# AdaLN block kernel: start-up and modulation work moved from the Vector engine to ScalarE and GpSimd, with a separate gate scratch buffer

A Trainium2 kernel in raw Bass, reviewed for correctness before it was run.

## The reference

~~~python
import numpy as np
import jax
import jax.numpy as jnp
def _softmax(x, axis=-1):
    return jax.nn.softmax(x, axis=axis)
def _gelu(x):
    return jax.nn.gelu(x, approximate=True)
def _silu(x):
    return jax.nn.silu(x)
def _sigmoid(x):
    return jax.nn.sigmoid(x)
def _layernorm(x, axis=-1, eps=1e-05):
    m = jnp.mean(x, axis=axis, keepdims=True)
    v = jnp.var(x, axis=axis, keepdims=True)
    return (x - m) / jnp.sqrt(v + eps)
def _scatter_add(tgt, idx, src, axis=0):
    return tgt.at[idx].add(src)
def _segment_sum(src, seg, n):
    return jax.ops.segment_sum(src, seg, n)
kernel_name = 'mk_adaln_d1_jaxref_r8_9634cd'
def setup_inputs(seed: int=0):
    np.random.seed(seed)
    _w = jnp.asarray
    def _L0_attn_setup():
        import jax, jax.numpy as jnp
        import numpy as np
        HIDDEN = 256
        NUM_HEADS = 16
        HEAD_DIM = 128
        WINDOW_SIZE = 64
        NUM_GLOBAL = 16
        SCALING = HEAD_DIM ** (-0.5)
        def _sliding_mask(q_len: int, kv_len: int) -> jnp.ndarray:
            q_pos = jnp.arange(q_len)[:, None]
            kv_pos = jnp.arange(kv_len)[None, :]
            half_window = WINDOW_SIZE // 2
            local = jnp.abs(q_pos - kv_pos) < half_window
            glob = (q_pos < NUM_GLOBAL) | (kv_pos < NUM_GLOBAL)
            mask = local | glob
            return jnp.where(mask, 0.0, -jnp.inf).astype(jnp.float32)
        key = jax.random.key(seed)
        ks = jax.random.split(key, 5)
        std = HIDDEN ** (-0.5)
        hidden_states = jax.random.normal(ks[0], (1, 512, HIDDEN), dtype=jnp.float32)
        Wq = jax.random.normal(ks[1], (HIDDEN, NUM_HEADS * HEAD_DIM), dtype=jnp.float32) * std
        Wk = jax.random.normal(ks[2], (HIDDEN, NUM_HEADS * HEAD_DIM), dtype=jnp.float32) * std
        Wv = jax.random.normal(ks[3], (HIDDEN, NUM_HEADS * HEAD_DIM), dtype=jnp.float32) * std
        Wo = jax.random.normal(ks[4], (NUM_HEADS * HEAD_DIM, HIDDEN), dtype=jnp.float32) * std
        return {'hidden_states': hidden_states, 'Wq': Wq, 'Wk': Wk, 'Wv': Wv, 'Wo': Wo}
    _L0_attn_in = _L0_attn_setup()
    def _L0_ffn_setup():
        import jax, jax.numpy as jnp
        import numpy as np
        DIM_IN = 256
        DIM_HIDDEN = 1024
        key = jax.random.key(seed)
        k_x, k_g, k_u, k_d = jax.random.split(key, 4)
        s_in = 1.0 / np.sqrt(DIM_IN)
        s_hid = 1.0 / np.sqrt(DIM_HIDDEN)
        x = jax.random.normal(k_x, (4, 256, DIM_IN), dtype=jnp.float32)
        w_gate = jax.random.uniform(k_g, (DIM_HIDDEN, DIM_IN), jnp.float32, -s_in, s_in)
        w_up = jax.random.uniform(k_u, (DIM_HIDDEN, DIM_IN), jnp.float32, -s_in, s_in)
        w_down = jax.random.uniform(k_d, (DIM_IN, DIM_HIDDEN), jnp.float32, -s_hid, s_hid)
        return {'x': x, 'w_gate': w_gate, 'w_up': w_up, 'w_down': w_down}
    _L0_ffn_in = _L0_ffn_setup()
    _L0_c = _w((lambda *s: np.random.randn(*s).astype(np.float32) * 0.05)(4, 256))
    _L0_wmod = _w((lambda *s: np.random.randn(*s).astype(np.float32) * 0.05)(256, 6 * 256) * 256 ** (-0.5))
    _d = {'L0_attn_hidden_states': _L0_attn_in['hidden_states'], 'L0_attn_Wq': _L0_attn_in['Wq'], 'L0_attn_Wk': _L0_attn_in['Wk'], 'L0_attn_Wv': _L0_attn_in['Wv'], 'L0_attn_Wo': _L0_attn_in['Wo'], 'L0_ffn_w_gate': _L0_ffn_in['w_gate'], 'L0_ffn_w_up': _L0_ffn_in['w_up'], 'L0_ffn_w_down': _L0_ffn_in['w_down'], 'L0_c': _L0_c, 'L0_wmod': _L0_wmod}
    _x0 = _d['L0_attn_hidden_states']
    _d['L0_attn_hidden_states'] = jax.random.normal(jax.random.fold_in(jax.random.key(seed), 1), (4, 256, 256), dtype=_x0.dtype)
    del _x0
    return _d
def reference(L0_attn_hidden_states, L0_attn_Wq, L0_attn_Wk, L0_attn_Wv, L0_attn_Wo, L0_ffn_w_gate, L0_ffn_w_up, L0_ffn_w_down, L0_c, L0_wmod):
    def _L0_attn_ref(hidden_states, Wq, Wk, Wv, Wo):
        import jax, jax.numpy as jnp
        import numpy as np
        HIDDEN = 256
        NUM_HEADS = 16
        HEAD_DIM = 128
        WINDOW_SIZE = 64
        NUM_GLOBAL = 16
        SCALING = HEAD_DIM ** (-0.5)
        def _sliding_mask(q_len: int, kv_len: int) -> jnp.ndarray:
            q_pos = jnp.arange(q_len)[:, None]
            kv_pos = jnp.arange(kv_len)[None, :]
            half_window = WINDOW_SIZE // 2
            local = jnp.abs(q_pos - kv_pos) < half_window
            glob = (q_pos < NUM_GLOBAL) | (kv_pos < NUM_GLOBAL)
            mask = local | glob
            return jnp.where(mask, 0.0, -jnp.inf).astype(jnp.float32)
        bsz, q_len, _ = hidden_states.shape
        q = (hidden_states @ Wq).reshape(bsz, q_len, NUM_HEADS, HEAD_DIM).transpose(0, 2, 1, 3)
        k = (hidden_states @ Wk).reshape(bsz, q_len, NUM_HEADS, HEAD_DIM).transpose(0, 2, 1, 3)
        v = (hidden_states @ Wv).reshape(bsz, q_len, NUM_HEADS, HEAD_DIM).transpose(0, 2, 1, 3)
        mask = _sliding_mask(q_len, q_len)[None, None]
        scores = jnp.einsum('bhqd,bhkd->bhqk', q, k) * SCALING + mask
        attn = jax.nn.softmax(scores.astype(jnp.float32), axis=-1).astype(q.dtype)
        out = jnp.einsum('bhqk,bhkd->bhqd', attn, v)
        out = out.transpose(0, 2, 1, 3).reshape(bsz, q_len, NUM_HEADS * HEAD_DIM)
        return out @ Wo
    def _L0_ffn_ref(x, w_gate, w_up, w_down):
        import jax, jax.numpy as jnp
        import numpy as np
        DIM_IN = 256
        DIM_HIDDEN = 1024
        gate = jnp.einsum('bsd,hd->bsh', x, w_gate)
        up = jnp.einsum('bsd,hd->bsh', x, w_up)
        gated = jax.nn.silu(gate) * up
        return jnp.einsum('bsh,dh->bsd', gated, w_down)
    x = L0_attn_hidden_states
    mod = (_silu(L0_c) @ L0_wmod).reshape(L0_c.shape[0], 6, 1, -1)
    sa, ca, ga, sb, cb, gb = (mod[:, 0], mod[:, 1], mod[:, 2], mod[:, 3], mod[:, 4], mod[:, 5])
    ga = (2 * (ga >= 0) - 1) * jnp.maximum(jnp.abs(ga), 0.25)
    gb = (2 * (gb >= 0) - 1) * jnp.maximum(jnp.abs(gb), 0.25)
    h = _layernorm(x, axis=-1) * (1 + ca) + sa
    x = x + ga * _L0_attn_ref(h, L0_attn_Wq, L0_attn_Wk, L0_attn_Wv, L0_attn_Wo)
    h = _layernorm(x, axis=-1) * (1 + cb) + sb
    x = x + gb * _L0_ffn_ref(h, L0_ffn_w_gate, L0_ffn_w_up, L0_ffn_w_down)
    return x
_drawn_inputs = setup_inputs
def setup_inputs(seed=0):
    import zlib
    import numpy as np
    out = dict(_drawn_inputs(seed))
    spreads = {}
    factors = {}
    for name, (base, spread) in spreads.items():
        noise = np.random.default_rng([zlib.crc32(name.encode()), seed]).standard_normal(out[name].shape)
        drawn = base * np.exp(spread * noise) if base else spread * noise
        out[name] = jnp.asarray(drawn.astype(out[name].dtype))
    for name, factor in factors.items():
        out[name] = (out[name] * factor).astype(out[name].dtype)
    return out
~~~

## The kernel before

This version passed the check below.

Parts that the change does not touch are left out, as marked.

~~~python
import concourse.bass as bass
from concourse import mybir
from contextlib import ExitStack
F32 = mybir.dt.float32
F32R = mybir.dt.float32r
I32 = mybir.dt.int32
ALU = mybir.AluOpType
ACT = mybir.ActivationFunctionType
B, S, D = 4, 256, 256
H, DH = 16, 128
F = 1024
P = 128
KT = D // P
NT = B * S // P
HALF = B * S // 2
GLOBAL = 16
WINDOW = 32
SCALE = DH ** -0.5
EPS = 1e-5
MASKED = -1e30
GATE_MIN = 0.25
ROOT_GUESS = float(0x5F3759DF)
REACH = P + GLOBAL + WINDOW
FAR = REACH - P
PAIRS = H // 2
UNITS = 2 * B
CHUNKS = 6
NM = F // P
GROUPS = NM // 2
SLOTS = 12
FFN_W = 3 * KT * F
FFN_STEP = FFN_W // PAIRS
FFN_PARTS = 3
def chunks_of(i, first_pair, last_pair):
    if last_pair:
        return ([i] if i < CHUNKS else []), 0
    return ([0], [1, 2], [3], [4, 5])[i % 4], (0 if first_pair and i < 4 else 1)
def token_order():
    return list(range(GLOBAL, GLOBAL + P)) + list(range(GLOBAL)) + list(range(GLOBAL + P, S))
PAIR_W = 2 * 2 * KT * DH + KT * 2 * DH + 2 * D
def adaln_block_kernel(nc, x, wattn, wffn, cT, wmod, mask, identity, out):
    ctx = ExitStack()
    with ctx:
        def sb(name, shape, dt=F32):
            return ctx.enter_context(nc.sbuf_tensor(name, shape, dt))
        def sem(name):
            return ctx.enter_context(nc.semaphore(name))
        x_sb = sb("x_sb", [P, NT, D])
        cT_sb = sb("cT_sb", [P, KT, B])
        wmod_sb = sb("wmod_sb", [P, KT, 6 * D])
        mask_sb = sb("mask_sb", [P, REACH + S])
        ident = sb("ident", [P, P])
        silu_c = sb("silu_c", [P, 3, KT * B])
        mod_rows = sb("mod_rows", [B, 6 * D])
        modT = sb("modT", [P, 4, KT, B])
        gates_bc = sb("gates_bc", [P, B, 2, D])
        stats = sb("stats", [P, NT, 6])
        mv = sb("mv", [P, NT, 2])
        root = sb("root", [P, 5, NT])
        haff = sb("haff", [P, 2, KT, S])
        hT = [sb(f"hT_{n}", [P, KT, B * S], F32R) for n in ("hi", "lo")]
        wqk_raw = sb("wqk_raw", [P, 2, 2 * KT * DH])
        wv_raw = sb("wv_raw", [P, KT, 2 * DH])
        wo_raw = sb("wo_raw", [P, 2, D])
        wqk = [sb(f"wqk_{n}", [P, 2, 2, KT, DH], F32R) for n in ("hi", "lo")]
        wv_s = [sb(f"wv_{n}", [P, KT, 2 * DH], F32R) for n in ("hi", "lo")]
        wo_s = [sb(f"wo_{n}", [P, 2, D], F32R) for n in ("hi", "lo")]
        wffn_raw = sb("wffn_raw", [P, FFN_STEP])
# ... lines 69 to 77 left out
        turn = sb("turn", [P, 1])
        acc = sb("acc", [P, NT, D])
        tanh_g = wmod_sb[:, 0, 0:2 * HALF].rearrange("p (r n) -> p r n", r=2)
        gated = wmod_sb[:, 1, 0:2 * HALF].rearrange("p (r n) -> p r n", r=2)
        def z_rows(layer, t):
            if layer == 0:
                return acc[:, t, :]
            return wmod_sb[:, t // 2 % 2, 2 * HALF + t % 2 * D:2 * HALF + (t % 2 + 1) * D]
        def gated_slot(part, g):
# ... lines 87 to 90 left out
        bank = [ctx.enter_context(nc.psum_tensor(f"bank{i}", [P, 512], F32)) for i in range(8)]
        proj_bank, score_bank = bank[0:3], bank[3:5]
        pT_bank, oT_bank, out_bank = bank[5], bank[6], bank[7]
        zT_bank = [[bank[3], bank[4], bank[5], bank[6]], [bank[0]] * B]
        gu_banks = ((bank[1], bank[2]), (bank[3], bank[4]))
        down_bank = [(bank[5], 0), (bank[5], D), (bank[6], 0), (bank[6], D),
                     (bank[7], 0), (bank[7], D), (bank[5], 0), (bank[6], 0)]
        gates_dram = nc.dram_tensor("gates_scratch", [B, 2 * D], F32).ap()
# ... lines 99 to 114 left out
        haff_ready = sem("haff_ready")
        hT_hi, hT_ready = sem("hT_hi"), sem("hT_ready")
        zeros, acc_zero = sem("zeros"), sem("acc_zero")
        wqk_split, wv_split, wo_split = sem("wqk_split"), sem("wv_split"), sem("wo_split")
# ... lines 119 to 132 left out
        def halves(pe, psum, a, b, first, last):
            (a_hi, a_lo), (b_hi, b_lo) = a, b
            pe.matmul(psum, a_hi, b_hi, start=first, stop=False)
            pe.matmul(psum, a_hi, b_lo, start=False, stop=False)
            return pe.matmul(psum, a_lo, b_hi, start=False, stop=last)
        @block.sync
        def _(sp):
            def load_x(half):
                tiles = slice(4 * half, 4 * half + 4)
                sp.dma_start(x_sb[:, tiles, :], x[:, tiles, :]).then_inc(x_in[half], 16)
            def load(pair, raw, start, width, arrived):
                sp.dma_start(raw, wattn[:, bass.ds(pair * PAIR_W + start, width)]).then_inc(arrived, 16)
            def load_qk(pair):
                load(pair, wqk_raw[:, :, :].rearrange("p a n -> p (a n)"), 0, 4 * KT * DH, wqk_in)
            def load_v(pair):
                load(pair, wv_raw[:, :, :].rearrange("p a n -> p (a n)"), 4 * KT * DH, 2 * KT * DH, wv_in)
            def load_o(pair):
                load(pair, wo_raw[:, :, :].rearrange("p a n -> p (a n)"), 6 * KT * DH, 2 * D, wo_in)
            def load_ffn(pair):
                sp.dma_start(wffn_raw[:, :], wffn[:, bass.ds(pair * FFN_STEP, FFN_STEP)]).then_inc(wffn_in, 16)
            load_x(0)
            load_qk(0)
            load_x(1)
            load_v(0)
            load_o(0)
            load_ffn(0)
            with sp.Fori(1, PAIRS) as pair:
                sp.wait_ge(wqk_split, 2 * pair)
                load_qk(pair)
                sp.wait_ge(wv_split, pair)
                load_v(pair)
                sp.wait_ge(wo_split, pair)
                load_o(pair)
                sp.wait_ge(wffn_split, FFN_PARTS * pair)
                load_ffn(pair)
            for t in range(NT):
                sp.wait_ge(y_ready, t + 1)
                sp.dma_start(out[:, t, :], acc[:, t, :]).then_inc(y_out, 16)
            sp.wait_ge(y_out, NT * 16)
        @block.gpsimd
        def _(pool):
            per_pair = 4 + FFN_PARTS
            def split_step(raw, hi, lo, done, count):
                pool.tensor_scalar(hi, raw, 1.0, 1.0, ALU.mult, ALU.mult).then_inc(chain_p, 1)
                pool.wait_ge(chain_p, count)
                pool.tensor_tensor(lo, raw, f(hi), ALU.subtract).then_inc(done, 1)
            def split_qk(pair, head, count):
                split_step(wqk_raw[:, head, :],
# ... lines 181 to 186 left out
            def split_ffn(pair, part, count):
                w = FFN_STEP // FFN_PARTS
                raw = wffn_raw[:, part * w:(part + 1) * w]
                hi = wffn_s[0][:, bass.ds(pair * FFN_STEP + part * w, w)]
                lo = wffn_s[1][:, bass.ds(pair * FFN_STEP + part * w, w)]
                pool.tensor_copy(hi, raw).then_inc(chain_p, 1)
                pool.wait_ge(chain_p, count)
                pool.tensor_tensor(lo, raw, f(hi), ALU.subtract).then_inc(wffn_split, 1)
            def normalise(n, i):
                pool.wait_ge(rinv_ready, n + 1)
                r = i % 2
                pool.tensor_tensor(prob[:, r, 0, 0:REACH], prob[:, r, 0, 0:REACH],
                                   rinv[:, r, 0:1].broadcast_to([P, REACH]), ALU.mult)
                pool.tensor_scalar(prob[:, r, 1, :], prob[:, r, 1, :], rinv[:, r, 1:2], 1.0,
                                   ALU.mult, ALU.mult).then_inc(softmax_ready, 1)
            pool.memset(prob[:, :, 0, REACH:S], 0.0)
            for part in range(2):
                last = pool.memset(f(pT[part][:, 1, REACH:S]), 0.0)
            last.then_inc(zeros, 1)
            pool.wait_ge(wqk_in, 16)
            split_qk(0, 0, 1)
            split_qk(0, 1, 2)
            pool.wait_ge(wv_in, 16)
            split_v(0, 3)
            pool.wait_ge(zT_ready, B)
            pool.memset(acc[:, :, :], 0.0).then_inc(acc_zero, 1)
            def after_attention(b):
                pool.wait_ge(gates_in, 16)
                pool.wait_ge(outp_added, B * (PAIRS - 1) + b + 1)
                tiles = slice(2 * b, 2 * b + 2)
                g = gates_bc[:, b:b + 1, 0, :].broadcast_to([P, 2, D])
                pool.tensor_tensor(acc[:, tiles, :], acc[:, tiles, :], g, ALU.mult).then_inc(chain_g, 1)
                grown[0] += 1
                pool.wait_ge(chain_g, grown[0])
                pool.tensor_tensor(x_sb[:, tiles, :], x_sb[:, tiles, :], acc[:, tiles, :], ALU.add)\
                    .then_inc(x2_ready, 1)
            grown = [0]
            def pair_of_heads(pair, last_pair):
                base = pair * per_pair + 3
                first_chunk = 12 * pair
                done = 0
                ffn_steps = (1, 2, 6) if last_pair else (1, 6, 7)
                for i in range(UNITS):
                    if i == 1:
                        pool.wait_ge(wffn_in, 16 * (pair + 1))
                    if i == 2 and not last_pair:
                        pool.wait_ge(wqk_in, 16 * (pair + 2))
                        pool.wait_ge(chunk_ready, first_chunk + CHUNKS + 2)
                    if i == 3:
                        pool.wait_ge(wo_in, 16 * (pair + 1))
                        if not (isinstance(pair, int) and pair == 0):
                            pool.wait_ge(outp_ready, B * pair)
                    if i == 4 and not last_pair:
                        pool.wait_ge(chunk_ready, first_chunk + CHUNKS + 4)
                    if i == 5 and not last_pair:
                        pool.wait_ge(wv_in, 16 * (pair + 2))
                        pool.wait_ge(chunk_ready, first_chunk + 2 * CHUNKS)
                    normalise(UNITS * pair + i, i)
                    done += 1
                    if i == 2 and not last_pair:
                        split_qk(pair + 1, 0, base + done)
                    elif i == 3:
                        split_o(pair, base + done)
                    elif i == 4 and not last_pair:
                        split_qk(pair + 1, 1, base + done)
                    elif i == 5 and not last_pair:
                        split_v(pair + 1, base + done)
                    elif i in ffn_steps:
                        split_ffn(pair, ffn_steps.index(i), base + done)
                    else:
                        done -= 1
                    if last_pair and i == 4:
                        after_attention(0)
            pair_of_heads(0, False)
            with pool.Fori(1, PAIRS - 1) as pair:
                pair_of_heads(pair, False)
            pair_of_heads(PAIRS - 1, True)
            after_attention(1)
            after_attention(2)
            for g in range(B * GROUPS):
                pool.wait_ge(gated_hi, g + 1)
                pool.tensor_tensor(gated_slot(1, g), gated[:, g % 2, :], f(gated_slot(0, g)), ALU.subtract)\
                    .then_inc(gated_lo, 1)
                if g == 1:
                    after_attention(3)
        @block.tensor
        def _(pe):
            sc = silu_c[:, 2, :].rearrange("p (k b) -> p k b", b=B)
            def modulation_T(ps):
                pe.wait_ge(wmod_in[0], 16)
                for q in range(2):
                    for m in range(KT):
                        at = (q * KT + m) * B
                        for k in range(KT):
                            last = pe.matmul(ps[:, at:at + B], wmod_sb[:, k, q * D + m * P:q * D + (m + 1) * P],
                                             sc[:, k, :], start=(k == 0), stop=(k == KT - 1))
                last.then_inc(modT_psum, 1)
            def modulation(third, ps):
                pe.wait_ge(wmod_in[1], 16)
                for k in range(KT):
                    last = pe.matmul(ps[0:B, :], sc[:, k, :], wmod_sb[:, k, third * 2 * D:(third + 1) * 2 * D],
                                     start=(k == 0), stop=(k == KT - 1))
                last.then_inc(mod_psum, 1)
            def transpose_modulation(ps):
                for q in range(2):
                    for m in range(KT):
                        col = (3 + q) * D + m * P
                        at = (q * KT + m) * B
                        last = pe.transpose(ps[:, at:at + B], mod_rows[:, col:col + P], ident[0:B, 0:B])
                last.then_inc(modT_psum, 1)
            def transpose_rows(layer, b):
                pe.wait_ge(z_ready, B * layer + b + 1)
                for k in range(KT):
                    for t in range(2):
                        last = pe.transpose(zT_bank[layer][b][:, k * S + t * P:k * S + (t + 1) * P],
                                            z_rows(layer, 2 * b + t)[:, k * P:(k + 1) * P], ident[:, :])
                last.then_inc(zT_ready, 1)
            pe.wait_ge(silu_ready, 1)
            modulation_T(bank[7])
# ... lines 306 to 356 left out
            def attend(n, c0, i):
                half, head, b = i // 4, i % 2, i // 2 % 2
                pe.wait_ge(chunk_lo, c0 + CHUNKS)
                pe.wait_ge(pT_lo, n + 1)
                if not (isinstance(n, int) and n < 1):
# ... lines 362 to 368 left out
            def project_out(u, n_done, pair, i):
# ... lines 370 to 380 left out
                last.then_inc(outp_ready, 1)
            pe.wait_ge(hT_ready, 2)
            for i in range(CHUNKS):
                chunk(i, weights_for(0, i), 0, i)
                if i == 4:
                    pe.wait_ge(mod_copied, 1)
                if i in (3, 4):
                    transpose_rows(0, i - 1)
            pe.wait_ge(zeros, 1)
            def pair_of_heads(pair, first_pair, last_pair):
                for i in range(UNITS):
                    n = UNITS * pair + i
# ... lines 393 to 398 left out
                    if first_pair and i == 0:
                        pe.wait_ge(modT_ready, 1)
                        modulation(2, bank[7])
                        pe.wait_ge(hT_ready, B)
                    if not (first_pair and i < 2):
                        attend(n - 2, c0 if i % 4 > 1 else c0 - CHUNKS, (i - 2) % UNITS)
# ... lines 405 to 408 left out
                    if first_pair and i == 2:
                        pe.wait_ge(mod_copied, 2)
                        transpose_modulation(bank[7])
                    for c in chunks[early:]:
# ... lines 413 to 426 left out
            def gate_up(b, j):
                g = GROUPS * b + j
                pe.wait_ge(hT_ready, B + b + 1)
                if g == 0:
                    pe.wait_ge(wffn_split, FFN_PARTS * PAIRS)
                    pe.wait_ge(chunk_lo, 2 * CHUNKS * PAIRS)
                if g == 1:
                    pe.wait_ge(masked, 2 * UNITS * PAIRS)
                if g >= 2:
                    pe.wait_ge(gated_done, g - 1)
                for kind in range(2):
                    for m in range(2):
                        for k in range(KT):
                            col = (kind * KT + k) * F + (2 * j + m) * P
                            last = halves(pe, gu_banks[g % 2][kind][:, m * S:(m + 1) * S],
                                          [w[:, col:col + P] for w in wffn_s],
                                          [t[:, k, b * S:(b + 1) * S] for t in hT], k == 0, k == KT - 1)
                    last.then_inc(gu_ready, 1)
            def down(b, tiles):
                for t in tiles:
                    ps_bank, at = down_bank[2 * b + t]
                    for m in range(NM):
# ... lines 449 to 462 left out
                    if j == 1 and b < B - 1:
                        down(b - 1, (0, 1))
                    if j == 2 and b < B - 1:
                        pe.wait_ge(haff_ready, B + b + 1)
                        transpose_rows(1, b + 1)
            pe.wait_ge(outp_added, B * PAIRS)
            down(B - 2, (0, 1))
            for t in range(2):
                pe.wait_ge(y_ready, 2 * t + 2)
                down(B - 1, (t,))
        @block.scalar
        def _(act):
            act.dma_start(cT_sb[:, :, :], cT).then_inc(c_in, 16)
            cols = (slice(0, 2 * D), slice(2 * D, 6 * D))
            act.dma_start(wmod_sb[:, :, cols[0]], wmod[:, :, cols[0]]).then_inc(wmod_in[0], 16)
            act.dma_start(ident[:, :], identity).then_inc(ident_in, 16)
            act.wait_ge(c_in, 16)
            act.activation(silu_c[:, 0, :], cT_sb[:, :, :].rearrange("p k b -> p (k b)"), ACT.Exp, scale=-1.0)\
               .then_inc(exp_c, 1)
            act.dma_start(wmod_sb[:, :, cols[1]], wmod[:, :, cols[1]]).then_inc(wmod_in[1], 16)
            act.dma_start(mask_sb[:, :], mask).then_inc(mask_in, 16)
            def modulate(layer, b):
                if layer == 0 and b == 0:
                    act.wait_ge(modT_ready, 1)
                act.wait_ge(zT_ready, B * layer + b + 1)
                if B * layer + b >= 2:
                    act.wait_ge(hT_ready, B * layer + b - 1)
                for k in range(KT):
                    last = act.activation(haff[:, b % 2, k, :], zT_bank[layer][b][:, k * S:(k + 1) * S],
                                          ACT.Identity, scale=modT[:, 2 * layer + 1, k, b:b + 1],
                                          bias=modT[:, 2 * layer, k, b:b + 1])
                last.then_inc(haff_ready, 1)
                act.wait_ge(haff_ready, B * layer + b + 1)
                act.activation(hT[0][:, :, b * S:(b + 1) * S], haff[:, b % 2, :, :], ACT.Copy).then_inc(hT_hi, 1)
            modulate(0, 0)
            modulate(0, 1)
            def chunk_copy(c, half, i):
                act.wait_ge(chunk_ready, c + 1)
                ps = proj_bank[i % 3]
                if i < 4:
                    dst = qkT[0][:, half, i // 2, i % 2, :]
                else:
                    t = 4 * half + 2 * (i - 4)
                    dst = v[0][:, t:t + 2, :].rearrange("p a b -> p (a b)")
                act.activation(dst, ps[:, :], ACT.Copy).then_inc(chunk_hi, 1)
            def exps(n, i):
                for t, width in ((0, REACH), (1, S)):
                    act.wait_ge(masked, 2 * n + t + 1)
                    p = prob[:, i % 2, t, 0:width]
                    act.activation(p, p, ACT.Exp, bias=nmax[:, i % 2, t:t + 1], scale=-1.0,
                                   accum_out=rsum[:, i % 2, t:t + 1]).then_inc(exp_done, 1)
            def pT_copy(n):
                act.wait_ge(pT_ready, n + 1)
                act.activation(pT[0][:, :, :].rearrange("p a b -> p (a b)")[:, 0:S + REACH],
                               pT_bank[:, 0:S + REACH], ACT.Copy).then_inc(pT_hi, 1)
            for i in range(CHUNKS):
                chunk_copy(i, 0, i)
                if i in (3, 4):
                    modulate(0, i - 1)
            act.wait_ge(zeros, 1)
            def oT_unit(pair, j):
                n = UNITS * pair + j
                act.wait_ge(oT_ready, n + 1)
                if not (isinstance(pair, int) and UNITS * pair + j < 4):
                    act.wait_ge(outp_ready, B * pair + j // 2 - 1)
                act.activation(oT[0][:, j % 4, :], oT_bank[:, 0:S], ACT.Copy).then_inc(oT_hi, 1)
            def pair_of_heads(pair, first_pair, last_pair):
                for i in range(UNITS):
                    n = UNITS * pair + i
                    c_seg = 0 if last_pair else i // 4
                    c_base, c_half = 2 * CHUNKS * pair + CHUNKS * (c_seg + 1), 1 - c_seg
                    chunks, early = chunks_of(i, first_pair, last_pair)
                    exps(n, i)
                    if not (first_pair and i < 2):
                        oT_unit(pair, i - 2)
                    for c in chunks[:early]:
                        chunk_copy(c_base + c, c_half, c)
                    if not (first_pair and i == 0):
                        pT_copy(n - 1)
                    for c in chunks[early:]:
                        chunk_copy(c_base + c, c_half, c)
                    if first_pair and i == 4:
                        act.wait_ge(gates_row, 2)
                        g_rows = mod_rows[:, :].rearrange("b (a c d) -> b a c d", a=2, c=3)[:, :, 2, :]
                        act.dma_start(gates_dram.rearrange("b (g d) -> b g d", g=2), g_rows).then_inc(gates_out, 16)
                    if first_pair and i == 6:
                        act.wait_ge(gates_out, 16)
                        act.dma_start(gates_bc[:, :, :, :].rearrange("p b g d -> p (b g d)"),
                                      gates_dram.rearrange("b n -> (b n)").partition_broadcast(P))\
                           .then_inc(gates_in, 16)
            pair_of_heads(0, True, False)
            with act.Fori(1, PAIRS - 1) as pair:
                pair_of_heads(pair, False, False)
            pair_of_heads(PAIRS - 1, False, True)
            modulate(1, 0)
            oT_unit(PAIRS, -2)
            pT_copy(UNITS * PAIRS - 1)
            for g in range(B * GROUPS):
# ... lines 561 to 570 left out
                if g >= SLOTS:
                    act.wait_ge(down_ready, 1)
                act.activation(gated_slot(0, g), gated[:, g % 2, :], ACT.Copy).then_inc(gated_hi, 1)
        @block.vector
        def _(dve):
            chained = [0]
            def link(ins):
                chained[0] += 1
                ins.then_inc(chain_v, 1)
                dve.wait_ge(chain_v, chained[0])
            def ln_stats(t0, n):
                for t in range(t0, t0 + n):
                    last = dve.bn_stats(stats[:, t, :], x_sb[:, t, :])
                link(last)
                for t in range(t0, t0 + n):
                    last = dve.bn_aggr(mv[:, t, :], stats[:, t, :])
                link(last)
                dve.tensor_scalar(root[:, 4, t0:t0 + n], mv[:, t0:t0 + n, 0], -1.0, None, ALU.mult)
                link(dve.tensor_scalar(root[:, 0, t0:t0 + n], mv[:, t0:t0 + n, 1], EPS, None, ALU.add))
            def root_rows(t0, n):
                return [root[:, r, t0:t0 + n] for r in range(4)]
            def root_guess(t0, n):
                var, y, a, _ = root_rows(t0, n)
                link(dve.tensor_scalar(a.bitcast(I32), var.bitcast(I32), 1, None, ALU.logical_shift_right))
                link(dve.tensor_scalar(y.bitcast(I32), a.bitcast(I32), -1.0, ROOT_GUESS, ALU.mult, ALU.add))
            def root_step(t0, n):
                var, y, a, b = root_rows(t0, n)
                link(dve.tensor_tensor(a, y, y, ALU.mult))
                link(dve.scalar_tensor_tensor(b, a, -0.5, var, ALU.mult, ALU.mult))
                link(dve.scalar_tensor_tensor(y, b, 1.5, y, ALU.add, ALU.mult))
            def ln_root(t0, n):
                root_guess(t0, n)
                for _ in range(3):
                    root_step(t0, n)
            def ln_rows(layer, t0, n):
                for t in range(t0, t0 + n):
                    last = dve.tensor_scalar(z_rows(layer, t), x_sb[:, t, :], root[:, 4, t:t + 1],
                                             root[:, 1, t:t + 1], ALU.add, ALU.mult)
                    if t % 2 == 1:
                        last.then_inc(z_ready, 1)
            def h_lo(layer, b):
                dve.wait_ge(hT_hi, B * layer + b + 1)
                dve.tensor_tensor(hT[1][:, :, b * S:(b + 1) * S], haff[:, b % 2, :, :],
                                  f(hT[0][:, :, b * S:(b + 1) * S]), ALU.subtract).then_inc(hT_ready, 1)
            def copy_modulation(third, ps):
                dve.wait_ge(mod_psum, third)
                dve.tensor_copy(mod_rows[:, third * 2 * D:(third + 1) * 2 * D], ps[0:B, :]).then_inc(mod_copied, 1)
            def copy_modT(j, ps):
                dve.wait_ge(modT_psum, j + 1)
                src = ps[:, 0:2 * KT * B].rearrange("p (q k b) -> p q k b", q=2, k=KT)
                dve.tensor_copy(modT[:, 2 * j, :, :], src[:, 0, :, :])
                dve.tensor_scalar(modT[:, 2 * j + 1, :, :], src[:, 1, :, :], 1.0, None, ALU.add)\
                   .then_inc(modT_ready, 1)
            def clamp_gate(which):
                g = mod_rows[:, (3 * which + 2) * D:(3 * which + 3) * D]
                sign, size = haff[0:B, 0, which, :], haff[0:B, 1, which, :]
                dve.tensor_scalar(sign, g, 0.0, 2.0, ALU.is_ge, ALU.mult)
                link(dve.tensor_scalar(size, g, -1.0, GATE_MIN, ALU.mult, ALU.max))
                link(dve.tensor_tensor(size, g, size, ALU.max))
                dve.scalar_tensor_tensor(g, sign, -1.0, size, ALU.add, ALU.mult).then_inc(gates_row, 1)
            dve.wait_ge(exp_c, 1)
            link(dve.tensor_scalar(silu_c[:, 1, :], silu_c[:, 0, :], 1.0, None, ALU.add))
            link(dve.reciprocal(silu_c[:, 0, :], silu_c[:, 1, :]))
            dve.tensor_tensor(silu_c[:, 2, :], silu_c[:, 0, :], cT_sb[:, :, :].rearrange("p k b -> p (k b)"),
                              ALU.mult).then_inc(silu_ready, 1)
            dve.wait_ge(x_in[0], 16)
            ln_stats(0, 4)
            ln_root(0, 4)
            ln_rows(0, 0, 4)
            copy_modT(0, bank[7])
            h_lo(0, 0)
            h_lo(0, 1)
            def chunk_rest(c, half, i):
                dve.wait_ge(chunk_hi, c + 1)
                ps = proj_bank[i % 3]
                if i < 4:
                    hi, lo = (t[:, half, i // 2, i % 2, :] for t in qkT)
                else:
                    t0 = 4 * half + 2 * (i - 4)
                    hi, lo = (t[:, t0:t0 + 2, :].rearrange("p a b -> p (a b)") for t in v)
                dve.tensor_tensor(lo, ps[:, :], f(hi), ALU.subtract).then_inc(chunk_lo, 1)
            def oT_rest(pair, j):
                n = UNITS * pair + j
                dve.wait_ge(oT_hi, n + 1)
                dve.tensor_tensor(oT[1][:, j % 4, :], oT_bank[:, 0:S], f(oT[0][:, j % 4, :]), ALU.subtract)\
                   .then_inc(oT_lo, 1)
            def mask_scores(n, i):
                for t, width in ((0, REACH), (1, S)):
                    dve.tensor_tensor_reduce(out=prob[:, i % 2, t, 0:width],
                                             in0=score_bank[i % 2][:, t * S:t * S + width],
                                             in1=mask_sb[:, t * REACH:t * REACH + width],
                                             scale=-SCALE, scalar=3e38, op0=ALU.add, op1=ALU.min,
                                             accum_out=nmax[:, i % 2, t:t + 1]).then_inc(masked, 1)
            def invert_sums(n, i):
                dve.wait_ge(exp_done, 2 * n + 2)
                dve.reciprocal(rinv[:, i % 2, :], rsum[:, i % 2, :]).then_inc(rinv_ready, 1)
            def pT_rest(n):
                dve.wait_ge(pT_hi, n + 1)
                hi, lo = (t[:, :, :].rearrange("p a b -> p (a b)")[:, 0:S + REACH] for t in pT)
                dve.tensor_tensor(lo, pT_bank[:, 0:S + REACH], f(hi), ALU.subtract).then_inc(pT_lo, 1)
            def add_output(u, b):
                dve.wait_ge(outp_ready, u + 1)
                a = acc[:, 2 * b:2 * b + 2, :]
                dve.tensor_tensor(a, out_bank[:, :].rearrange("p (t d) -> p t d", t=2), a, ALU.add)\
                   .then_inc(outp_added, 1)
            dve.wait_ge(x_in[1], 16)
            ln_stats(4, 4)
            copy_modulation(1, bank[6])
            chunk_rest(0, 0, 0)
            ln_root(4, 4)
            chunk_rest(1, 0, 1)
            ln_rows(0, 4, 4)
            chunk_rest(2, 0, 2)
            chunk_rest(3, 0, 3)
            h_lo(0, 2)
            chunk_rest(4, 0, 4)
            h_lo(0, 3)
            chunk_rest(5, 0, 5)
            dve.wait_ge(zeros, 1)
            dve.wait_ge(mask_in, 16)
            def pair_of_heads(pair, first_pair, last_pair):
                for i in range(UNITS):
                    n = UNITS * pair + i
                    c_seg = 0 if last_pair else i // 4
                    c_base, c_half = 2 * CHUNKS * pair + CHUNKS * (c_seg + 1), 1 - c_seg
                    chunks, early = chunks_of(i, first_pair, last_pair)
                    if not (first_pair and i < 2):
                        dve.wait_ge(pT_ready, n - 1)
                    dve.wait_ge(scores_ready, n + 1)
                    dve.memset(turn[:, :], 0.0)
                    mask_scores(n, i)
                    if last_pair and i == 6:
                        root_guess(0, 2)
                        root_step(0, 2)
                    if last_pair and i == 7:
                        ln_rows(1, 0, 2)
                    invert_sums(n, i)
                    if last_pair and i == 6:
                        root_step(0, 2)
                    if not (first_pair and i < 2):
                        oT_rest(pair, i - 2)
                    if first_pair and i == 0:
                        copy_modulation(2, bank[7])
                    for c in chunks[:early]:
                        chunk_rest(c_base + c, c_half, c)
                    if not (first_pair and i == 0):
                        pT_rest(n - 1)
                    for c in chunks[early:]:
                        chunk_rest(c_base + c, c_half, c)
                    if first_pair and i == 2:
                        copy_modT(1, bank[7])
                        clamp_gate(0)
                    if first_pair and i == 3:
                        clamp_gate(1)
                        dve.wait_ge(acc_zero, 1)
                    if i % 2 == 0 and not (first_pair and i < 4):
                        add_output(B * pair + (i - 4) // 2, (i - 4) // 2 % B)
                    if last_pair and i == 5:
                        dve.wait_ge(x2_ready, 1)
                        ln_stats(0, 2)
                    if last_pair and i == 6:
                        root_step(0, 2)
            pair_of_heads(0, True, False)
            with dve.Fori(1, PAIRS - 1) as pair:
                pair_of_heads(pair, False, False)
            pair_of_heads(PAIRS - 1, False, True)
            oT_rest(PAIRS, -2)
            h_lo(1, 0)
            pT_rest(UNITS * PAIRS - 1)
            add_output(B * PAIRS - 2, 2)
            def finish(t, n):
                ps_bank, at = down_bank[t]
                ps = ps_bank[:, at:at + n * D].rearrange("p (t d) -> p t d", t=n)
                tiles = slice(t, t + n)
                g = gates_bc[:, t // 2:t // 2 + 1, 1, :].broadcast_to([P, n, D])
                link(dve.tensor_tensor(acc[:, tiles, :], ps, g, ALU.mult))
                dve.tensor_tensor(acc[:, tiles, :], acc[:, tiles, :], x_sb[:, tiles, :], ALU.add)\
                   .then_inc(y_ready, n)
            for g in range(B * GROUPS):
                b, j = g // GROUPS, g % GROUPS
                dve.wait_ge(tanh_done, g + 1)
                t = tanh_g[:, g % 2, :]
                link(dve.scalar_tensor_tensor(t, t, 1.0, gu_banks[g % 2][0][:, :], ALU.add, ALU.mult))
                dve.wait_ge(gu_ready, 2 * g + 2)
                if g >= 2:
                    dve.wait_ge(gated_lo, g - 1)
                dve.scalar_tensor_tensor(gated[:, g % 2, :], t, 0.5, gu_banks[g % 2][1][:, :],
                                         ALU.mult, ALU.mult).then_inc(gated_done, 1)
                if g == 0:
                    oT_rest(PAIRS, -1)
# ... lines 761 to 766 left out
                if g == GROUPS + 1:
                    dve.wait_ge(x2_ready, B)
                    ln_stats(4, 4)
                    ln_root(4, 4)
                    dve.wait_ge(zT_ready, B + 2)
                    ln_rows(1, 4, 4)
                if j == 2 and b < B - 1:
# ... lines 774 to 782 left out
_OUTS = [((P, NT, D), "float32")]
def kernel(**inputs):
# ... lines 785 to 808 left out
    for name, value in named:
        value = _np.ascontiguousarray(value)
        arrays[f"in_{name}"] = value
        args.append(nc.dram_tensor(f"in_{name}", value.shape, _mybir.dt.from_np(value.dtype),
                                   kind="ExternalInput").ap())
    for i, (shape, dtype) in enumerate(_OUTS):
        args.append(nc.dram_tensor(f"out_{i}", shape, _mybir.dt.from_np(_np.dtype(dtype)),
# ... lines 816 to 822 left out
~~~

## The change

The change shortens the Vector engine's queue at the start of the kernel. Both modulation copies out of PSUM move to ScalarE. The gate clamps, and the low halves of `hT` for batches 2 and 3, move to GpSimd. The clamp is rewritten as five simple GpSimd steps with its own scratch `gate_tmp`. The small `cT` load goes first on the sync queue, and the layer-norm rows of the second half are interleaved more finely with the chunk work.

~~~diff
--- before.py
+++ after.py
@@ -52,8 +52,9 @@
         ident = sb("ident", [P, P])
         silu_c = sb("silu_c", [P, 3, KT * B])
         mod_rows = sb("mod_rows", [B, 6 * D])
         modT = sb("modT", [P, 4, KT, B])
+        gate_tmp = sb("gate_tmp", [B, 2, D])
         gates_bc = sb("gates_bc", [P, B, 2, D])
         stats = sb("stats", [P, NT, 6])
         mv = sb("mv", [P, NT, 2])
         root = sb("root", [P, 5, NT])
@@ -149,8 +150,9 @@
             def load_o(pair):
                 load(pair, wo_raw[:, :, :].rearrange("p a n -> p (a n)"), 6 * KT * DH, 2 * D, wo_in)
             def load_ffn(pair):
                 sp.dma_start(wffn_raw[:, :], wffn[:, bass.ds(pair * FFN_STEP, FFN_STEP)]).then_inc(wffn_in, 16)
+            sp.dma_start(cT_sb[:, :, :], cT).then_inc(c_in, 16)
             load_x(0)
             load_qk(0)
             load_x(1)
             load_v(0)
@@ -198,8 +200,26 @@
                 pool.tensor_tensor(prob[:, r, 0, 0:REACH], prob[:, r, 0, 0:REACH],
                                    rinv[:, r, 0:1].broadcast_to([P, REACH]), ALU.mult)
                 pool.tensor_scalar(prob[:, r, 1, :], prob[:, r, 1, :], rinv[:, r, 1:2], 1.0,
                                    ALU.mult, ALU.mult).then_inc(softmax_ready, 1)
+            chained = [0]
+            def link(ins):
+                chained[0] += 1
+                ins.then_inc(chain_g, 1)
+                pool.wait_ge(chain_g, chained[0])
+            def clamp_gate(which):
+                pool.wait_ge(mod_copied, which + 1)
+                g = mod_rows[:, (3 * which + 2) * D:(3 * which + 3) * D]
+                sign, size = gate_tmp[:, 0, :], gate_tmp[:, 1, :]
+                link(pool.tensor_scalar(sign, g, 0.0, 2.0, ALU.is_ge, ALU.mult))
+                link(pool.tensor_scalar(sign, sign, -1.0, 1.0, ALU.add, ALU.mult))
+                link(pool.tensor_tensor(size, sign, g, ALU.mult))
+                link(pool.tensor_scalar(size, size, GATE_MIN, 1.0, ALU.max, ALU.mult))
+                pool.tensor_tensor(g, sign, size, ALU.mult).then_inc(gates_row, 1)
+            def h_lo(b):
+                pool.wait_ge(hT_hi, b + 1)
+                pool.tensor_tensor(hT[1][:, :, b * S:(b + 1) * S], haff[:, b % 2, :, :],
+                                   f(hT[0][:, :, b * S:(b + 1) * S]), ALU.subtract).then_inc(hT_ready, 1)
             pool.memset(prob[:, :, 0, REACH:S], 0.0)
             for part in range(2):
                 last = pool.memset(f(pT[part][:, 1, REACH:S]), 0.0)
             last.then_inc(zeros, 1)
@@ -207,22 +227,22 @@
             split_qk(0, 0, 1)
             split_qk(0, 1, 2)
             pool.wait_ge(wv_in, 16)
             split_v(0, 3)
-            pool.wait_ge(zT_ready, B)
+            clamp_gate(0)
+            pool.wait_ge(hT_ready, 2)
+            h_lo(2)
+            h_lo(3)
             pool.memset(acc[:, :, :], 0.0).then_inc(acc_zero, 1)
             def after_attention(b):
                 pool.wait_ge(gates_in, 16)
                 pool.wait_ge(outp_added, B * (PAIRS - 1) + b + 1)
                 tiles = slice(2 * b, 2 * b + 2)
                 g = gates_bc[:, b:b + 1, 0, :].broadcast_to([P, 2, D])
-                pool.tensor_tensor(acc[:, tiles, :], acc[:, tiles, :], g, ALU.mult).then_inc(chain_g, 1)
-                grown[0] += 1
-                pool.wait_ge(chain_g, grown[0])
+                link(pool.tensor_tensor(acc[:, tiles, :], acc[:, tiles, :], g, ALU.mult))
                 pool.tensor_tensor(x_sb[:, tiles, :], x_sb[:, tiles, :], acc[:, tiles, :], ALU.add)\
                     .then_inc(x2_ready, 1)
-            grown = [0]
-            def pair_of_heads(pair, last_pair):
+            def pair_of_heads(pair, first_pair, last_pair):
                 base = pair * per_pair + 3
                 first_chunk = 12 * pair
                 done = 0
                 ffn_steps = (1, 2, 6) if last_pair else (1, 6, 7)
@@ -233,9 +253,9 @@
                         pool.wait_ge(wqk_in, 16 * (pair + 2))
                         pool.wait_ge(chunk_ready, first_chunk + CHUNKS + 2)
                     if i == 3:
                         pool.wait_ge(wo_in, 16 * (pair + 1))
-                        if not (isinstance(pair, int) and pair == 0):
+                        if not first_pair:
                             pool.wait_ge(outp_ready, B * pair)
                     if i == 4 and not last_pair:
                         pool.wait_ge(chunk_ready, first_chunk + CHUNKS + 4)
                     if i == 5 and not last_pair:
@@ -254,14 +274,16 @@
                     elif i in ffn_steps:
                         split_ffn(pair, ffn_steps.index(i), base + done)
                     else:
                         done -= 1
+                    if first_pair and i == 0:
+                        clamp_gate(1)
                     if last_pair and i == 4:
                         after_attention(0)
-            pair_of_heads(0, False)
+            pair_of_heads(0, True, False)
             with pool.Fori(1, PAIRS - 1) as pair:
-                pair_of_heads(pair, False)
-            pair_of_heads(PAIRS - 1, True)
+                pair_of_heads(pair, False, False)
+            pair_of_heads(PAIRS - 1, False, True)
             after_attention(1)
             after_attention(2)
             for g in range(B * GROUPS):
                 pool.wait_ge(gated_hi, g + 1)
@@ -471,9 +493,8 @@
                 pe.wait_ge(y_ready, 2 * t + 2)
                 down(B - 1, (t,))
         @block.scalar
         def _(act):
-            act.dma_start(cT_sb[:, :, :], cT).then_inc(c_in, 16)
             cols = (slice(0, 2 * D), slice(2 * D, 6 * D))
             act.dma_start(wmod_sb[:, :, cols[0]], wmod[:, :, cols[0]]).then_inc(wmod_in[0], 16)
             act.dma_start(ident[:, :], identity).then_inc(ident_in, 16)
             act.wait_ge(c_in, 16)
@@ -493,10 +514,15 @@
                                           bias=modT[:, 2 * layer, k, b:b + 1])
                 last.then_inc(haff_ready, 1)
                 act.wait_ge(haff_ready, B * layer + b + 1)
                 act.activation(hT[0][:, :, b * S:(b + 1) * S], haff[:, b % 2, :, :], ACT.Copy).then_inc(hT_hi, 1)
+            def copy_modulation(third, ps):
+                act.wait_ge(mod_psum, third)
+                act.activation(mod_rows[:, third * 2 * D:(third + 1) * 2 * D], ps[0:B, :], ACT.Copy)\
+                   .then_inc(mod_copied, 1)
             modulate(0, 0)
             modulate(0, 1)
+            copy_modulation(1, bank[6])
             def chunk_copy(c, half, i):
                 act.wait_ge(chunk_ready, c + 1)
                 ps = proj_bank[i % 3]
                 if i < 4:
@@ -532,8 +558,10 @@
                     c_seg = 0 if last_pair else i // 4
                     c_base, c_half = 2 * CHUNKS * pair + CHUNKS * (c_seg + 1), 1 - c_seg
                     chunks, early = chunks_of(i, first_pair, last_pair)
                     exps(n, i)
+                    if first_pair and i == 0:
+                        copy_modulation(2, bank[7])
                     if not (first_pair and i < 2):
                         oT_unit(pair, i - 2)
                     for c in chunks[:early]:
                         chunk_copy(c_base + c, c_half, c)
@@ -611,24 +639,14 @@
             def h_lo(layer, b):
                 dve.wait_ge(hT_hi, B * layer + b + 1)
                 dve.tensor_tensor(hT[1][:, :, b * S:(b + 1) * S], haff[:, b % 2, :, :],
                                   f(hT[0][:, :, b * S:(b + 1) * S]), ALU.subtract).then_inc(hT_ready, 1)
-            def copy_modulation(third, ps):
-                dve.wait_ge(mod_psum, third)
-                dve.tensor_copy(mod_rows[:, third * 2 * D:(third + 1) * 2 * D], ps[0:B, :]).then_inc(mod_copied, 1)
             def copy_modT(j, ps):
                 dve.wait_ge(modT_psum, j + 1)
                 src = ps[:, 0:2 * KT * B].rearrange("p (q k b) -> p q k b", q=2, k=KT)
                 dve.tensor_copy(modT[:, 2 * j, :, :], src[:, 0, :, :])
                 dve.tensor_scalar(modT[:, 2 * j + 1, :, :], src[:, 1, :, :], 1.0, None, ALU.add)\
                    .then_inc(modT_ready, 1)
-            def clamp_gate(which):
-                g = mod_rows[:, (3 * which + 2) * D:(3 * which + 3) * D]
-                sign, size = haff[0:B, 0, which, :], haff[0:B, 1, which, :]
-                dve.tensor_scalar(sign, g, 0.0, 2.0, ALU.is_ge, ALU.mult)
-                link(dve.tensor_scalar(size, g, -1.0, GATE_MIN, ALU.mult, ALU.max))
-                link(dve.tensor_tensor(size, g, size, ALU.max))
-                dve.scalar_tensor_tensor(g, sign, -1.0, size, ALU.add, ALU.mult).then_inc(gates_row, 1)
             dve.wait_ge(exp_c, 1)
             link(dve.tensor_scalar(silu_c[:, 1, :], silu_c[:, 0, :], 1.0, None, ALU.add))
             link(dve.reciprocal(silu_c[:, 0, :], silu_c[:, 1, :]))
             dve.tensor_tensor(silu_c[:, 2, :], silu_c[:, 0, :], cT_sb[:, :, :].rearrange("p k b -> p (k b)"),
@@ -674,19 +692,15 @@
                 dve.tensor_tensor(a, out_bank[:, :].rearrange("p (t d) -> p t d", t=2), a, ALU.add)\
                    .then_inc(outp_added, 1)
             dve.wait_ge(x_in[1], 16)
             ln_stats(4, 4)
-            copy_modulation(1, bank[6])
             chunk_rest(0, 0, 0)
             ln_root(4, 4)
+            ln_rows(0, 4, 2)
             chunk_rest(1, 0, 1)
-            ln_rows(0, 4, 4)
-            chunk_rest(2, 0, 2)
-            chunk_rest(3, 0, 3)
-            h_lo(0, 2)
-            chunk_rest(4, 0, 4)
-            h_lo(0, 3)
-            chunk_rest(5, 0, 5)
+            ln_rows(0, 6, 2)
+            for i in range(2, CHUNKS):
+                chunk_rest(i, 0, i)
             dve.wait_ge(zeros, 1)
             dve.wait_ge(mask_in, 16)
             def pair_of_heads(pair, first_pair, last_pair):
                 for i in range(UNITS):
@@ -708,21 +722,17 @@
                     if last_pair and i == 6:
                         root_step(0, 2)
                     if not (first_pair and i < 2):
                         oT_rest(pair, i - 2)
-                    if first_pair and i == 0:
-                        copy_modulation(2, bank[7])
                     for c in chunks[:early]:
                         chunk_rest(c_base + c, c_half, c)
                     if not (first_pair and i == 0):
                         pT_rest(n - 1)
                     for c in chunks[early:]:
                         chunk_rest(c_base + c, c_half, c)
                     if first_pair and i == 2:
                         copy_modT(1, bank[7])
-                        clamp_gate(0)
                     if first_pair and i == 3:
-                        clamp_gate(1)
                         dve.wait_ge(acc_zero, 1)
                     if i % 2 == 0 and not (first_pair and i < 4):
                         add_output(B * pair + (i - 4) // 2, (i - 4) // 2 % B)
                     if last_pair and i == 5:
~~~

## The check

The check is the build for the chip, then a run in the instruction-level simulator with its race detector on. The run must end, and the outputs must be finite and agree with the reference within bounds. The ways it can end:

A. it passes
B. a data race: two accesses to the same memory (SBUF, PSUM or DRAM) that nothing orders, a PSUM bank conflict among them
C. a semaphore race: a wait that different increments can meet, or an increment or clear that is not ordered with a wait and can change what the wait sees
D. deadlock or hang: instructions wait on each other for ever, whether the build finds the cycle, the simulator stops, or the run times out
E. NaN or inf turns up in an output or on the way
F. wrong values: finite, but they differ from the reference by more than the check allows
G. a read of memory that was never written or still holds another tile's data, or an access out of bounds
H. the build refuses the kernel: no space, an operand or instruction that the hardware rules do not allow, or a check of the builder such as low-precision accumulation
I. the chip stops the program with an error

## The review, before the run

**`acc`: z rows, then zero.** The explicit `pool.wait_ge(zT_ready, B)` before `pool.memset(acc...)` is gone. The memset now follows `h_lo(3)`, which waits `hT_hi >= 4`. ScalarE raises that only in `modulate(0, 3)`, after `act.wait_ge(zT_ready, 4)`. PE's transposes, and the Vector writes before them, are therefore still ordered ahead of the memset. Vector still waits `acc_zero` before its first `add_output`. Safe.

**`hT_ready`, now raised by two engines.** Vector raises it to 1 and 2. Pool waits `hT_ready >= 2` before raising 3 and 4. Vector's fifth increment comes after PE has passed `pe.wait_ge(hT_ready, B)` and fed it scores. The order is fixed, so each threshold is met by one known increment.

**`haff` slots.**
- `modulate(0,2)` and `modulate(0,3)` wait for 1 and 2, the Vector reads.
- `modulate(1,0)` and `modulate(1,1)` wait for 3 and 4, the Pool reads.
- The clamp no longer borrows `haff`.

**`mod_rows`.**
- ScalarE writes columns 2D–4D, then 4D–6D, raising `mod_copied` to 1 and 2.
- `clamp_gate(0)` touches 2D–3D after 1, and `clamp_gate(1)` touches 5D–6D after 2.
- PE's `transpose_modulation` reads 3D–5D after 2, disjoint from both clamps.
- The gates DMA waits `gates_row >= 2`; Pool supplies exactly two increments.

**PSUM.**
- Bank 6: PE modulation, ScalarE copy, then `pe.wait_ge(mod_copied, 1)` before `transpose_rows(0, 3)`.
- Bank 7: `modT_ready >= 1`, modulation, ScalarE copy, `mod_copied >= 2`, transpose, Vector `copy_modT(1)`. No two engines overlap.
- Bank 5 is reused for pT after PE's `hT_ready >= 4`, which implies ScalarE has finished reading it.

**Deadlock.**
- Pool blocks on `mod_copied >= 1`; ScalarE gives it after `modulate(0, 1)`. The visible chunk loop has no modulation call, so PE must issue the first `modulation` before it.
- `h_lo(2)` and `h_lo(3)` need ScalarE's modulates, interleaved with chunk copies 3 and 4. Vector's `ln_rows(0,4,2)` and `ln_rows(0,6,2)` supply `z_ready` 3 and 4.
- At unit 0, PE issues `modulation(2, bank[7])` before waiting `hT_ready >= 4`. ScalarE's `copy_modulation(2)` therefore does not wait on Pool's `h_lo`. No cycle.

**`chain_g` counts.** There are four links per clamp and one per `after_attention`, with totals 4, 8, 9, 10, 11, 12. No link falls inside `pool.Fori`, so the Python counter matches the hardware. `chain_p` bases are unchanged.

**`cT_sb`.** `c_in` still reaches 16. ScalarE waits for it, and Vector is ordered through `exp_c`.

**Numerics.** `(g>=0)*2`, then minus 1, gives the sign. `sign*g` gives |g|, then max 0.25, then times sign. This matches the reference, including at zero. `gate_tmp` is written before every read. Every dependent Pool step inside a clamp is linked.

**Space.** Summing the visible buffers, with the omitted ones inferred from their indexing, gives about 208.8 kB per partition before. `gate_tmp` adds 2,048 bytes, for about 210.9 kB. The Trainium skill's SBUF page gives about 208 KiB usable, or 212,992 bytes. It is tight but fits.

**Instruction legality.** Pool takes only SBUF operands here. It already wrote float32r outputs in `split_step`. `is_ge` and `max` on Pool are new in this kernel.

**Least trusted place: `gate_tmp` shared by both clamps.** The last step of `clamp_gate(0)`, `pool.tensor_tensor(g, sign, size, ALU.mult)`, raises only `gates_row`, which Pool never waits on. `clamp_gate(1)` later overwrites `sign`. The waits in between (`hT_ready >= 2`, `hT_hi`, `rinv_ready`, `mod_copied >= 2`) do not depend on that step.

Only Pool's program order separates this read from the later write. It is write-after-read on one engine, on the same four partitions, so one core handles both. Two `h_lo` instructions, the `acc` memset and a `normalise` lie between. The data hazard is closed on an in-order engine. A detector that demanded a semaphore even here would object. The old code's separate `which` slots avoided the question.

Chances: A 64%, B 19%, C 4%, D 3%, E 1%, F 3%, G 1%, H 5%, I 0%.

Forecast: A

## The result

The version failed with a data race.

~~~text
RaceCondition: Single-core race (core 0)
WRITE(gate_tmp) without proper synchronization with prior op READ(gate_tmp) which is Pool instruction #19, but this WRITE is only synchronized with Pool instructions through #18.
Prior Instruction I-136 :  PL TensorTensor wait:S[chain_g]>=4 out=[dt.float32@mod_rows_set+512:[[1536, 4], [1, 256]]] in=[dt.float32@gate_tmp_set:[[512, 4], [1, 256]], dt.float32@gate_tmp_set+256:[[512, 4], [1, 256]]] op=AluOpType.mult  update:S[gates_row]++1
Current Instruction I-147 :  PL TensorScalarPtr wait:S[mod_copied]>=2 out=[dt.float32@gate_tmp_set:[[512, 4], [1, 256]]] in=[dt.float32@mod_rows_set+1280:[[1536, 4], [1, 256]], 0, 2] op0=AluOpType.is_ge reverse0=False op1=AluOpType.mult reverse1=False apply_transpose=False is_tensor_scalar_addr=False is_scalar_tensor_tensor=False is_tensor_tensor_scan=False negate_second_output=False  update:S[chain_g]++1
~~~

## The repair

A later version passed the same check. Against the failing version:

~~~diff
--- before.py
+++ after.py
@@ -202,18 +202,20 @@
                 pool.tensor_scalar(prob[:, r, 1, :], prob[:, r, 1, :], rinv[:, r, 1:2], 1.0,
                                    ALU.mult, ALU.mult).then_inc(softmax_ready, 1)
             chained = [0]
             def link(ins):
                 chained[0] += 1
                 ins.then_inc(chain_g, 1)
                 pool.wait_ge(chain_g, chained[0])
             def clamp_gate(which):
                 pool.wait_ge(mod_copied, which + 1)
+                if which == 1:
+                    pool.wait_ge(gates_row, 1)
                 g = mod_rows[:, (3 * which + 2) * D:(3 * which + 3) * D]
                 sign, size = gate_tmp[:, 0, :], gate_tmp[:, 1, :]
                 link(pool.tensor_scalar(sign, g, 0.0, 2.0, ALU.is_ge, ALU.mult))
                 link(pool.tensor_scalar(sign, sign, -1.0, 1.0, ALU.add, ALU.mult))
                 link(pool.tensor_tensor(size, sign, g, ALU.mult))
                 link(pool.tensor_scalar(size, size, GATE_MIN, 1.0, ALU.max, ALU.mult))
                 pool.tensor_tensor(g, sign, size, ALU.mult).then_inc(gates_row, 1)
             def h_lo(b):
                 pool.wait_ge(hT_hi, b + 1)
~~~

## Why

**The fault.** `clamp_gate(0)` and `clamp_gate(1)` use the same scratch: `sign, size = gate_tmp[:, 0, :], gate_tmp[:, 1, :]` does not depend on `which`. Four of the five steps go through `link`, which raises `chain_g` and makes Pool wait for it. The fifth does not:

`pool.tensor_tensor(g, sign, size, ALU.mult).then_inc(gates_row, 1)`

It reads both halves of `gate_tmp` and raises only `gates_row`. Pool never waits on that semaphore in the failing version. The only visible waiter is ScalarE, at `act.wait_ge(gates_row, 2)` in unit 4 of the first pair, which needs both clamps finished.

**How the message arises.** The offsets identify the two instructions.

- The prior one writes `mod_rows_set+512`. That is column 2D, so `which` is 0. It reads `gate_tmp_set` and `gate_tmp_set+256`, waits `chain_g>=4` and updates `gates_row`, so it is the last step of `clamp_gate(0)`.
- The current one reads `mod_rows_set+1280`. That is column 5D, so `which` is 1. It writes `gate_tmp_set`, applies `is_ge` and waits `mod_copied>=2`, so it is the first step of `clamp_gate(1)`.

Pool's own wait for `chain_g` at 4 proves the fourth step complete, which fits "through #18". Instruction #19 is the next one.

After it Pool waits for `hT_ready >= 2` (Vector), `hT_hi` (ScalarE), `rinv_ready` (Vector) and `mod_copied >= 2` (ScalarE). By the tool's verdict none of these follows from the end of #19. The later Pool instructions raise `hT_ready`, `acc_zero` and `softmax_ready`, but Pool reaches the overwrite without a wait that leads back from one of them.

In `mod_copied`'s case the code shows part of the reason: PE issues `modulation(2, bank[7])` before `pe.wait_ge(hT_ready, B)`, so the modulation that ScalarE's second copy reads does not wait for Pool's `h_lo`. The read and the overwrite are therefore ordered only by Pool's queue, which the detector does not accept as proof that the read has finished.

The earlier version had the same unlinked last step, on Vector, but used `haff[0:B, 0, which, :]` and `haff[0:B, 1, which, :]`. Each clamp had its own slots, so there was no scratch reuse to order between the two clamps.

**The repair.** Both added lines form one wait: `if which == 1:` and `pool.wait_ge(gates_row, 1)`. Only the two clamps raise `gates_row`, and the second increment comes after this wait, so 1 can only mean that the fifth step of `clamp_gate(0)` is complete. The wait stands before all of the second clamp's writes, so it covers `sign` and `size` alike. It cannot deadlock, because the increment belongs to an instruction earlier in the same queue, itself waiting only on `chain_g`.

This is a real ordering edge from the read to the overwrite, not a way round the detector. Nothing else differs in the repair as shown. The moves to ScalarE, the `h_lo` calls on Pool, the `cT` load and the new `ln_rows` order all stayed and passed.

**Not settled.** The evidence does not show how the tool numbers Pool instructions: counting the visible calls does not lead plainly to 19. Two sets of slots in `gate_tmp`, as in the old code, would also remove the reuse, but another 2,048 bytes on top of about 210.9 kB leaves no room to spare and may not fit; not run.

## On a chip

Probably only the checker objects. The Trainium skill's "GPSIMD Engine Reference" says a core starts its share of the next Pool instruction after finishing its share of the last, and that the danger lies in partitions another core wrote; `gate_tmp` has four partitions, which fit in one core's sixteen if it starts at partition 0, and several Pool instructions lie between the read and the overwrite. No chip run is shown.

## The review in hindsight

The review found the exact place. It named the unlinked last step of `clamp_gate(0)`, said that it "raises only `gates_row`, which Pool never waits on", listed the intervening waits and found that none depended on it. It then gave B 19% and forecast A.

The step that went wrong is: "The data hazard is closed on an in-order engine. A detector that demanded a semaphore even here would object." The first sentence argues about the chip, while the forecast concerned a check run with its race detector on. That the detector would accept queue order as proof of completion was assumed, not shown by any line.

The code pointed the other way. `link` and `split_step` put a semaphore wait between dependent steps on one engine. The Vector root steps link every instruction, even though they run in one queue. The old clamp avoided the question with separate `which` slots, as the review itself noted. A suspicion that ended in "only Pool's program order" was still open and should have carried the forecast.

The rest held up. Its findings on `acc`, `hT_ready`, `haff`, `mod_rows`, the PSUM banks and `chain_g` agree with the repaired version passing on one added wait.

## What to carry to other kernels

When work moves to another engine with a new scratch buffer, compare the slot count with the old buffer. If two calls now share a slot, the first writer of the second call needs a wait that covers the last reader of the first call, directly or through later work, or an explicit drain between them. Check the last step of a linked chain in particular, since it often raises a different semaphore that its own engine never waits on. In this check, queue order on Pool did not count as ordering a read before a later overwrite.
